# A change to a kernel

A Trainium2 kernel in raw Bass. Each change is traced through the code before it is run; then its result is given, and at the end why.

## The inputs

The reference program's inputs, by name, type and shape:

~~~text
x: float32 [2, 1024, 256]
ctx_1024: float32 [2, 77, 256]
mask_BxS2_bk0: bool [2, 77]
g_xattn: float32 [1]
g_ffn: float32 [1]
L0_xattn_W: float32 [256, 256]
L0_xattn_b: float32 [256]
L0_ffn_w_router: float32 [256, 8]
L0_ffn_fc1_w: float32 [8, 256, 512]
L0_ffn_fc2_w: float32 [8, 256, 256]
L0_ffn_gate_w: float32 [256, 512]
L0_ffn_up_w: float32 [256, 512]
L0_ffn_down_w: float32 [512, 256]
~~~

## The kernel

This version passes the check below. Parts that the changes do not touch are left out, as marked.

~~~python
import concourse.bass as bass
from concourse import mybir
from contextlib import ExitStack
F32 = mybir.dt.float32
F32R = mybir.dt.float32r
BF16 = mybir.dt.bfloat16
I32 = mybir.dt.int32
U8 = mybir.dt.uint8
ALU = mybir.AluOpType
ACT = mybir.ActivationFunctionType
X = mybir.AxisListType.X
P = 128
B, S, D = 2, 1024, 256
J = 77
E, I = 8, 256
F = 512
TOK = B * S
NT = TOK // P
TB = S // P
NG = 8
GT = NT // NG
GN = GT * P
K = D // P
FC = F // P
NS = 4
SN = TOK // NS
ST = SN // P
UNITS = NS * FC
REGION = TOK + P
PAD_ROW = E * REGION
ROW = D + 4
N_TILES = (2 * TOK + E * (P - 1)) // P
NOWHERE = 1.0e6
BIG = 1.0e30
EPS = 1e-5
SCH = 6
WCH = 3 * E
CHUNKS = SCH + WCH
SLOTS = 4
LOADS = 8
SMALL = 2 + K + K * E
NH = 2
HT = NT // NH
IN_A = 7
HELD = 3
U0 = UNITS - HELD
MID = tuple(IN_A + 2 * i for i in range(5))
LAST = tuple(range(CHUNKS - 3, CHUNKS))
LATER = {3: 1, 4: 1, 5: 1, 6: 1, 7: 1, 8: 2, 9: 2, 10: 3, 11: 3}
ORDER = list(range(SCH + 8)) + list(range(SCH + 12, CHUNKS)) + list(range(SCH + 8, SCH + 12))
def build(nc, x, ctx_t, ctx_in, mask, small, W_t, chunks, out):
    rows = nc.dram_tensor("rows", [PAD_ROW + P, ROW], F32).ap()
    parts = nc.dram_tensor("parts", [2 * TOK, D], F32).ap()
    x_v = x.rearrange("b (p t) d -> b p t d", t=TB)
    out_v = out.rearrange("b (p t) d -> b p t d", t=TB)
    parts_v = parts.rearrange("(k b p t) d -> k b p t d", k=2, b=B, t=TB)
    with ExitStack() as ctx:
        here = [16640]
        def at_byte(name, shape, dt, byte):
            return nc.alloc_sbuf_tensor_at(name, shape, dt, offset=byte)
        def sb(name, shape, dt=F32):
            n = 1
            for d in shape[1:]:
                n *= d
            n *= 2 if dt is BF16 else 1 if dt is U8 else 4
            h = at_byte(name, shape, dt, here[0])
            here[0] += (n + 31) // 32 * 32
            return h
        def sem(name):
            return ctx.enter_context(nc.semaphore(name))
# ... lines 71 to 78 left out
        hrows_at = here[0]
        hrows = sb("hrows", [P, NT, ROW])
        ht_hi_at = here[0]
        ht_hi = sb("ht_hi", [P, K, TOK], F32R)
# ... lines 83 to 126 left out
        before = sb("before", [P, P], BF16)
# ... lines 128 to 167 left out
        t_w = sb("t_w", [P, N_TILES], I32)
        t_off = sb("t_off", [P, N_TILES], I32)
        t_offf = sb("t_offf", [P, N_TILES])
        dst_tmp = sb("dst_tmp", [P, N_TILES])
        dst = sb("dst", [P, N_TILES], I32)
        w_t = sb("w_t", [P, N_TILES])
        pad_rows = sb("pad_rows", [P, ROW])
        assert here[0] <= 229376, here[0]
        bank = [ctx.enter_context(nc.psum_tensor(f"bank{i}", [P, 512], F32)) for i in range(8)]
        GU = ((bank[0], bank[1]), (bank[2], bank[3]))
        BD = ((bank[4], bank[7]), (bank[5], bank[6]), (bank[4], bank[7]), (bank[5], bank[6]))
        BP = (bank[1], bank[7])
        M_H, M_Y, M_A, M_X = (bank[0], bank[1]), (bank[4], bank[7]), bank[3], bank[2]
        names = """const_i const_c const_r const_m stats1 mean1 var_first pre1 rstd1 xn_first xn_ready yp_ps yp_r tanh_g tg_half mask_b wr_h wr_l
            xt_ps xt_h xt_l wt_h wt_l y_h y_l xp_ps xp sc_ps sc_in sc_max sc_exp eT_ps eT_h eT_l mt_ps s_inv resid stats2 mean2 pre2 pow2 rstd2 h_ready
            hT_ps ht_h ht_l lg_ps lg_read rt picked rank_ps placed wts low_expert w_sign w_tanh fields slots t_expm scattered pads tb tiles_known
            chunk_h chunk_lp chunk_lv gate_ps up_ps sil prod act_h act_l dn_ps dn_added
            xT_ps xT_h xT_l h1_ps m_sil m_prod aT_ps aT_h aT_l y2_ps y_sb dst_t dst_f w_f
            low_added done last_ps outs""".split()
        s = {n: sem(n) for n in names}
        x_in = [sem(f"x_in{g}") for g in range(NG)]
        small_in, wt_in, yT_in, y_in, mask_in = (sem(n) for n in ("small_in", "wt_in", "yT_in", "y_in", "mask_in"))
        chunk_in = [sem(f"chunk_in{i}") for i in range(CHUNKS // 2)]
        tile_in = [sem(f"tile_in{i}") for i in range(LOADS)]
        part_out = [sem(f"part_out{i}") for i in range(SLOTS)]
        low_in = [sem(f"low_in{g}") for g in range(NS)]
        high_in = [sem(f"high_in{g}") for g in range(NS)]
        def after(eng, name, value):
            if not (isinstance(value, int) and value <= 0):
                eng.wait_ge(s[name], value)
        def bc_mid(ap, n):
            return ap.unsqueeze(1).broadcast_to([ap.shape[0], n, ap.shape[1]])
        def bc_last(ap, n):
            return ap.unsqueeze(2).broadcast_to([ap.shape[0], ap.shape[1], n])
        def at(t3, i):
            return t3[:, bass.ds(i, 1), :].rearrange("p a d -> p (a d)")
        def batch_of(g):
            return g // (NG // B)
        def chunk_bufs(i):
            c = ORDER[i]
            raw_, hi_, lo_ = (sw_raw, sw_hi, sw_lo) if c < SCH else (ew_raw, ew_hi, ew_lo)
            c = c if c < SCH else c - SCH
            return raw_[:, c, :], hi_[:, c, :], lo_[:, c, :]
        def by_pool(i):
            return i < IN_A or i in MID + LAST
        def chunks_at(slot_):
            return 1 if 1 <= slot_ <= IN_A else 0
        def cut_lo(eng, i):
            after(eng, "chunk_h", i + 1)
            raw_, hi_, lo_ = chunk_bufs(i)
            eng.tensor_tensor(out=lo_, in0=raw_, in1=hi_.bitcast(F32), op=ALU.subtract)\
                .then_inc(s["chunk_lp" if by_pool(i) else "chunk_lv"], 1)
        block = ctx.enter_context(nc.Block())
        @block.sync
        def _(sp):
            def load_x(g):
                b, t = g // (NG // B), GT * (g % (NG // B))
                sp.dma_start(acc[:, GT * g:GT * g + GT, :], x_v[b, :, t:t + GT, :]).then_inc(x_in[g], 16)
            sp.dma_start(acc[0:P // 2, 0:GT, :], x_v[0, 0:P // 2, 0:GT, :]).then_inc(x_in[0], 16)
            load_x(1)
            sp.dma_start(sm[:], small).then_inc(small_in, 16)
            sp.dma_start(mrow[:], mask).then_inc(mask_in, 16)
            sp.wait_ge(x_in[0], 32)
            for g in range(2, NG):
                load_x(g)
            for i in range(0, CHUNKS, 2):
                c = ORDER[i]
                to = sw_raw[:, c:c + 2, :] if c < SCH else ew_raw[:, c - SCH:c - SCH + 2, :]
                sp.dma_start(to, chunks[c:c + 2].rearrange("c p n -> p c n")).then_inc(chunk_in[i // 2], 16)
            after(sp, "const_r", 6)
            sp.dma_start(rows[PAD_ROW:PAD_ROW + P, :], pad_rows[:]).then_inc(s["pads"], 16)
            after(sp, "tb", 2)
            for e in range(E):
                c = sp.value_load(cnti[0:1, 0, e:e + 1], min_val=0, max_val=TOK)
                sp.dma_start(rows[bass.ds(c + e * REGION, P), :], pad_rows[:]).then_inc(s["pads"], 16)
            after(sp, "pads", 16 * (E + 1))
            after(sp, "scattered", 16 * 2 * NT)
            after(sp, "tiles_known", 3)
            for t in range(N_TILES):
                after(sp, "xT_ps", t - LOADS + 1)
                after(sp, "w_f", t - LOADS + 1)
                off = sp.value_load(t_off[0:1, t:t + 1], min_val=0, max_val=PAD_ROW)
                sp.dma_start(hrows[:, t % LOADS, :], rows[bass.ds(off, P), :]).then_inc(tile_in[t % LOADS], 16)
            for part, landed, buf in ((0, low_in, low_buf), (1, high_in, high_buf)):
                least = (TOK if part == 0 else 2 * TOK) // P // SLOTS
                n = [sp.value_load(turns_n[0:1, part, p:p + 1], min_val=16 * least, max_val=16 * N_TILES)
                     for p in range(SLOTS)]
                for p in range(SLOTS):
                    sp.wait_ge(part_out[p], n[p])
                for g in range(NS):
                    b, t = g // (NS // B), ST * (g % (NS // B))
                    sp.dma_start(buf[:, ST * g:ST * g + ST, :], parts_v[part, b, :, t:t + ST, :])\
                        .then_inc(landed[g], 16)
            for g in range(NS - 1):
                after(sp, "done", g + 1)
                b, t = g // (NS // B), ST * (g % (NS // B))
                sp.dma_start(out_v[b, :, t:t + ST, :], acc[:, ST * g:ST * g + ST, :]).then_inc(s["outs"], 16)
            after(sp, "dn_added", TOK // P)
            sp.dma_start(out_v[B - 1, :, TB - 2:TB, :], acc[:, NT - 2:NT, :]).then_inc(s["outs"], 16)
            for p in range(SLOTS):
                sp.wait_ge(part_out[p], 16 * ((N_TILES + SLOTS - 1 - p) // SLOTS))
            after(sp, "outs", 16 * (NS + 1))
        @block.gpsimd
        def _(pool):
            pool.memset(ident[:], 0.0).then_inc(s["const_i"], 1)
            pool.memset(half[:], -0.5).then_inc(s["const_m"], 1)
            pool.wait_ge(s["const_i"], 1)
            pool.affine_select(out=ident[:], in_=ident[:], compare_op=ALU.not_equal, fill=1.0, base=0,
                               pattern=[[-1, P]], channel_multiplier=1).then_inc(s["const_i"], 1)
            pool.wait_ge(s["const_m"], 1)
            pre = {"1": 0, "2": 0}
# ... lines 279 to 285 left out
            def rstd_first(g0, g1):
                pool.wait_ge(s["mean1"], g1)
                rstd("1", slice(GT * g0, GT * g1), ve1, mv1, nm1, rs1).then_inc(s["rstd1"], g1 - g0)
# ... lines 289 to 304 left out
            pool.memset(ones[:], 1.0).then_inc(s["const_c"], 1)
            norm_first(1)
            rstd_first(2, 3)
            def constants():
                pool.wait_ge(s["const_c"], 1)
                pool.affine_select(out=before[:], in_=ones[:], compare_op=ALU.is_gt, fill=0.0, base=0,
                                   pattern=[[1, P]], channel_multiplier=-1).then_inc(s["const_c"], 1)
                for t_, step_, n_, base_, by_row in ((e_m8, 1, E, -E, 0), (e_reg, REGION, E, 0, 0),
                                                     (tix, 1, N_TILES, 0, 0), (e9, 1, E + 1, 0, 0),
                                                     (down3, -1, SLOTS, SLOTS - 1, 0)):
                    pool.iota(t_[:], pattern=[[step_, n_]], base=base_, channel_multiplier=by_row,
                              allow_small_or_imprecise_dtypes=True).then_inc(s["const_c"], 1)
                pool.iota(hrows[:, :, D].rearrange("p (b t) -> p b t", b=B), pattern=[[S, B], [1, TB]], base=0,
                          channel_multiplier=TB, allow_small_or_imprecise_dtypes=True).then_inc(s["const_r"], 1)
                pool.memset(pad_rows[:, 0:D], 0.0).then_inc(s["const_r"], 1)
                pool.memset(pad_rows[:, D:D + 1], NOWHERE).then_inc(s["const_r"], 1)
                pool.memset(pad_rows[:, D + 1:ROW], 0.0).then_inc(s["const_r"], 3)
            def weight_fields(h):
                sl = slice(HT * h, HT * h + HT)
                after(pool, "tg_half", 2)
                after(pool, "w_tanh", h + 1)
                pool.tensor_scalar(hrows[:, sl, D + 2], wsm[:, 3, sl], tgh[:, 0:1], tgh[:, 0:1], ALU.mult, ALU.add)\
                    .then_inc(s["fields"], 1)
                pool.tensor_scalar(hrows[:, sl, D + 3], wsm[:, 3, sl], tgh[:, 1:2], None, ALU.mult)\
                    .then_inc(s["fields"], 1)
            def scatter(h, n0, n1):
                if n0 == 0:
                    after(pool, "h_ready", HT * (h + 1))
                    after(pool, "fields", 2 * (h + 1))
                    after(pool, "low_expert", h + 1)
                    after(pool, "const_r", 6)
                    after(pool, "slots", h + 1)
                for n in range(n0, n1):
                    k, i = n % 2, n // 2
                    pool.indirect_dma_start(
                        out=rows, out_offset=bass.IndirectOffsetOnAxis(ap=slot[:, h, k, i:i + 1], axis=0),
                        in_=hrows[:, HT * h + i, :], in_offset=None, bounds_check=PAD_ROW - 1, oob_is_err=False,
                    ).then_inc(s["scattered"], 16)
            done = 0
# ... lines 344 to 384 left out
        def _(a):
# ... lines 386 to 389 left out
            def hi(out_, in_, name):
                return a.activation(out_, in_, ACT.Identity).then_inc(s[name], 1)
            def cut_hi(i):
                a.wait_ge(chunk_in[i // 2], 16)
                if i == IN_A:
                    after(a, "mt_ps", NG)
                if i == CHUNKS - 4:
                    after(a, "tiles_known", 3)
                hi(chunk_bufs(i)[1], chunk_bufs(i)[0], "chunk_h")
# ... lines 399 to 403 left out
            def cut_context():
                a.wait_ge(y_in, 16)
                after(a, "tanh_g", 1)
                a.activation(y_hi[:], y_raw[:], ACT.Identity, scale=tg[0:J, 0:1]).then_inc(s["y_h"], 1)
            def context_relu():
                after(a, "yp_ps", 1)
                for o in range(K):
                    a.activation(yp[:, o, :], bank[5][:, o * B * J:(o + 1) * B * J], ACT.Relu, bias=bcol[:, o:o + 1])\
                        .then_inc(s["yp_r"], 1)
            def copy_xt(g):
                after(a, "xt_ps", g + 1)
                after(a, "xp_ps", K * (g - 1))
                hi(xt_hi[g % 2][:].rearrange("p k n -> p (k n)"), bank[0][:], "xt_h")
            def project_relu(g):
                after(a, "sc_ps", g - 1)
                for o in range(K):
                    after(a, "xp_ps", K * g + o + 1)
                    a.activation(xp[g % 2][:, o, :], BP[o][:, 0:GN], ACT.Relu, bias=bcol[:, o:o + 1])\
                        .then_inc(s["xp"], 1)
            def softmax_exp(g):
                after(a, "sc_max", g + 1)
                for j in range(GT):
                    i = GT * g + j
                    a.activation(s_in[g % 2][:, j, :], s_in[g % 2][:, j, :], ACT.Exp, bias=s_max[:, i:i + 1],
                                 accum_out=s_sum[:, i:i + 1]).then_inc(s["sc_exp"], 1)
            def copy_eT(g):
                after(a, "eT_ps", g + 1)
                after(a, "mt_ps", g - 1)
                hi(eT_hi[g % 2][:], bank[3][0:J, 0:GN], "eT_h")
            def norm_second(g):
                after(a, "rstd2", g + 1)
                for j in range(GT):
                    i = GT * g + j
                    a.activation(hrows[:, i, 0:D], acc[:, i, :], ACT.Identity, bias=nb2[:, i:i + 1],
                                 scale=rs2[:, i:i + 1]).then_inc(s["h_ready"], 1)
            def turn_h(g):
                after(a, "hT_ps", g + 1)
                hi(ht_hi[:, :, g * GN:(g + 1) * GN], bank[5][:].rearrange("p (k n) -> p k n", k=K), "ht_h")
            def silu(n):
                after(a, "gate_ps", n + 1)
                after(a, "act_l", n - 1)
                a.activation(act[:, n % 2, :], GU[n % 2][0][:], ACT.Silu).then_inc(s["sil"], 1)
            def silu_hi(n):
                after(a, "prod", n + 1)
                after(a, "dn_ps", n - 1)
                hi(act_hi[:, n % 2, :], act[:, n % 2, :], "act_h")
            def weight_tanh(h):
                sl = slice(HT * h, HT * h + HT)
                after(a, "wts", 3 * (h + 1))
                a.activation(wsm[:, 3, sl], wsm[:, 2, sl], ACT.Tanh).then_inc(s["w_tanh"], 1)
            done = 0
            copy_xt(0)
            context_relu()
            cut_context()
            for t in range(NG):
                if t > 4:
                    norm_second(t - 3)
                if t == 4:
                    turn_h(0)
                if 0 <= t - 1:
                    softmax_exp(t - 1)
                project_relu(t)
                if t == 4:
                    norm_second(1)
                if t <= 3:
                    copy_xt(t + 1)
                if 0 <= t - 1:
                    copy_eT(t - 1)
                if t == 3:
                    norm_second(0)
                if 4 <= t < NG - 1:
                    copy_xt(t + 1)
                if 0 <= t - 4:
                    turn_h(t - 3)
                for i in range(done, done + chunks_at(t)):
                    cut_hi(i)
                done += chunks_at(t)
            norm_second(NG - 3)
            turn_h(NG - 3)
            softmax_exp(NG - 1)
            copy_eT(NG - 1)
            weight_tanh(0)
            silu(0)
            norm_second(NG - 2)
            silu(1)
            silu_hi(0)
            turn_h(NG - 2)
            silu_hi(1)
            norm_second(NG - 1)
            silu(2)
            turn_h(NG - 1)
            silu_hi(2)
            i = IN_A
            for n in range(3, U0 - 1):
                if n == 5:
                    weight_tanh(1)
                silu(n)
                more = 3 if n < 8 else 2
                for j in range(i, i + more):
                    cut_hi(j)
                i += more
                silu_hi(n)
            def m_x(t, p):
                after(a, "xT_ps", t + 1)
                after(a, "h1_ps", t - 1)
                hi(m_xt_hi[:, p, :], M_X[:, 0:D], "xT_h")
            def m_silu(t, p):
                after(a, "h1_ps", t + 1)
                after(a, "aT_ps", t - 1)
                a.activation(act[:, p, 0:I], M_H[p][:, 0:I], ACT.Silu).then_inc(s["m_sil"], 1)
            def m_a(t, p):
                after(a, "aT_ps", t + 1)
                after(a, "y2_ps", t - 1)
                hi(act_hi[:, p, 0:I], M_A[:, 0:I], "aT_h")
            def m_y(t, p):
                after(a, "y2_ps", t + 1)
                after(a, "w_f", t + 1)
                if t >= SLOTS:
                    a.wait_ge(part_out[t % SLOTS], 16 * (t // SLOTS))
                a.activation(y_out[:, t % SLOTS, :], M_Y[p][:, 0:D], ACT.Identity, scale=w_t[:, t:t + 1])\
                    .then_inc(s["y_sb"], 1)
            silu(U0 - 1)
# ... lines 526 to 550 left out
            after(a, "dn_added", TOK // P - 2)
            a.dma_start(out_v[B - 1, :, TB - ST:TB - 2, :], acc[:, NT - ST:NT - 2, :]).then_inc(s["outs"], 16)
        @block.vector
        def _(v):
            TT, TS, STT = v.tensor_tensor, v.tensor_scalar, v.scalar_tensor_tensor
            def lo(out_, in_, hi_, name):
                return TT(out_, in_, hi_.bitcast(F32), ALU.subtract).then_inc(s[name], 1)
            def stats_first(g):
                v.wait_ge(x_in[g], 16 if g else 32)
                for j in range(GT):
                    v.bn_stats(st1[:, GT * g + j, :], acc[:, GT * g + j, :]).then_inc(s["stats1"], 1)
                v.wait_ge(s["stats1"], GT * g + GT)
                for j in range(GT):
                    ins = v.bn_aggr(mv1[:, GT * g + j, :], st1[:, GT * g + j, :])
                ins.then_inc(s["mean1"], 1)
            def softmax_in(g):
                after(v, "sc_ps", g + 1)
                after(v, "eT_ps", g - 1)
                TT(s_in[g % 2][:], bank[2][:, 0:GT * J].rearrange("p (t j) -> p t j", t=GT),
                   bc_mid(mbias[:, batch_of(g), :], GT), ALU.add).then_inc(s["sc_in"], 1)
                after(v, "sc_in", g + 1)
                v.tensor_reduce(s_max[:, GT * g:GT * g + GT], s_in[g % 2][:], X, ALU.max, negate=True)\
                    .then_inc(s["sc_max"], 1)
            def softmax_out(g):
                sl = slice(GT * g, GT * g + GT)
                after(v, "sc_exp", GT * (g + 1))
                v.reciprocal(s_inv[:, sl], s_sum[:, sl]).then_inc(s["s_inv"], 1)
            def residual(g):
                after(v, "mt_ps", g + 1)
                after(v, "s_inv", g + 1)
                for j in range(GT):
                    i = GT * g + j
                    STT(out=acc[:, i, :], in0=bank[4][:, j * D:j * D + D], scalar=s_inv[:, i:i + 1], in1=acc[:, i, :],
                        op0=ALU.mult, op1=ALU.add).then_inc(s["resid"], 1)
            def stats_second(g):
                for j in range(GT):
                    after(v, "resid", GT * g + j + 1)
                    v.bn_stats(st2[:, GT * g + j, :], acc[:, GT * g + j, :]).then_inc(s["stats2"], 1)
                after(v, "stats2", GT * g + GT)
                for j in range(GT):
                    ins = v.bn_aggr(mv2[:, GT * g + j, :], st2[:, GT * g + j, :])
                ins.then_inc(s["mean2"], 1)
            def turn_x(g):
                after(v, "xt_h", g + 1)
                lo(xt_lo[g % 2][:].rearrange("p k n -> p (k n)"), bank[0][:],
                   xt_hi[g % 2][:].rearrange("p k n -> p (k n)"), "xt_l")
            def turn_e(g):
                after(v, "eT_h", g + 1)
                lo(eT_lo[g % 2][:], bank[3][0:J, 0:GN], eT_hi[g % 2][:], "eT_l")
            def turn_h(g):
                after(v, "ht_h", g + 1)
                sl = slice(g * GN, (g + 1) * GN)
                lo(ht_lo[:, :, sl], bank[5][:].rearrange("p (k n) -> p k n", k=K), ht_hi[:, :, sl], "ht_l")
            def product(n):
                after(v, "sil", n + 1)
                after(v, "up_ps", n + 1)
                TT(act[:, n % 2, :], act[:, n % 2, :], GU[n % 2][1][:], ALU.mult).then_inc(s["prod"], 1)
            def product_lo(n):
                after(v, "act_h", n + 1)
                after(v, "dn_ps", n - 1)
                lo(act_lo[:, n % 2, :], act[:, n % 2, :], act_hi[:, n % 2, :], "act_l")
# ... lines 612 to 659 left out
            def second_choice(h):
                sl = slice(HT * h, HT * h + HT)
                then(STT(out=lg[:], in0=oh[:, 0], scalar=-BIG, in1=lg[:], op0=ALU.mult, op1=ALU.add))
                top(h, 1)
                TT(pick[:, sl, :], oh[:, 0], oh[:, 1], ALU.add).then_inc(s["picked"], 1)
            def weigh(h):
                sl = slice(HT * h, HT * h + HT)
                after(v, "picked", h + 1)
                TT(wsm[:, 0, sl], idx[:, 0, sl], idx[:, 1, sl], ALU.is_lt).then_inc(s["wts"], 1)
                TT(wsm[:, 1, sl], mx[:, 0, sl], mx[:, 1, sl], ALU.subtract).then_inc(s["wts"], 1)
                TT(hrows[:, sl, D + 1], idx[:, 0, sl], idx[:, 1, sl], ALU.min).then_inc(s["low_expert"], 1)
                after(v, "wts", 3 * h + 2)
                STT(out=wsm[:, 2, sl], in0=wsm[:, 0, sl], scalar=-0.5, in1=wsm[:, 1, sl], op0=ALU.add, op1=ALU.mult)\
                    .then_inc(s["wts"], 1)
            def slots(h, ps):
                after(v, "rank_ps", h + 1)
                rk = ps[:, 0:HT * E].rearrange("p (t e) -> p t e", e=E)
                TT(place[:], rk, bc_mid(e_reg[:], HT), ALU.add).then_inc(s["placed"], 1)
                after(v, "placed", h + 1)
                then(TT(q[:].rearrange("p k t e -> p k (t e)"), oh[:].rearrange("p k t e -> p k (t e)"),
                        bc_mid(place[:].rearrange("p t e -> p (t e)"), 2), ALU.mult))
                then(v.tensor_reduce(slotf[:], q[:], X, ALU.add))
                v.tensor_copy(slot[:, h], slotf[:]).then_inc(s["slots"], 1)
            def cut_later(u):
                mine = [i for i in range(IN_A, CHUNKS) if i not in MID + LAST]
                first = sum(m for w, m in LATER.items() if w < u)
                for i in mine[first:first + LATER.get(u, 0)]:
                    cut_lo(v, i)
                    after(v, "chunk_lv", mine.index(i) + 1)
            turn_x(1)
            after(v, "mask_b", 1)
            for t in range(1, NG):
                softmax_in(t - 1)
                if 2 <= t:
                    residual(t - 2)
                if 0 <= t - 2:
                    stats_second(t - 2)
                if t == 4:
                    turn_h(0)
                if t == 1:
                    after(v, "y_h", 1)
                    STT(out=y_lo[:], in0=y_raw[:], scalar=tg[0:J, 0:1], in1=y_hi[:].bitcast(F32), op0=ALU.mult,
                        op1=ALU.subtract).then_inc(s["y_l"], 1)
                    stats_first(4)
                if t == NG - 1:
                    after(v, "const_c", 7)
                    read_logits(0)
                softmax_out(t - 1)
                if t == 2:
                    stats_first(5)
                if t <= 2:
                    turn_x(t + 1)
                if t == NG - 1:
                    first_choice(0)
                turn_e(t - 1)
                if 3 <= t < NG - 1:
                    turn_x(t + 1)
                if t == 3:
                    stats_first(6)
                if t == 4:
                    stats_first(7)
                if 0 <= t - 4:
                    turn_h(t - 3)
            softmax_in(NG - 1)
            second_choice(0)
            weigh(0)
            turn_e(NG - 1)
            turn_h(NG - 3)
            slots(0, bank[7])
            residual(NG - 2)
            stats_second(NG - 2)
            softmax_out(NG - 1)
            product(0)
            residual(NG - 1)
            stats_second(NG - 1)
            product_lo(0)
            product(1)
            turn_h(NG - 2)
            product_lo(1)
            product(2)
            turn_h(NG - 1)
            product_lo(2)
            read_logits(1)
            first_choice(1)
            product(3)
            second_choice(1)
            product_lo(3)
            cut_later(3)
            weigh(1)
            product(4)
            cut_later(4)
            slots(1, bank[5])
            v.tensor_copy(cnt[:], bank[5][:, HT * E:(HT + 1) * E]).then_inc(s["tb"], 1)
            product_lo(4)
            product(5)
            add_down(0)
            cut_later(5)
            product_lo(5)
            n["tb"] = 1
            v.wait_ge(s["tb"], 1)
# ... lines 760 to 799 left out
            def m_x(t, p):
                after(v, "xT_h", t + 1)
                lo(m_xt_lo[:, p, :], M_X[:, 0:D], m_xt_hi[:, p, :], "xT_l")
            def m_dst(t):
# ... lines 804 to 808 left out
                after(v, "dst_t", t + 1)
                TT(dst[:, t:t + 1], dst_tmp[:, t:t + 1], hrows[:, i, D:D + 1], ALU.add).then_inc(s["dst_f"], 1)
                STT(out=w_t[:, t:t + 1], in0=dst_tmp[:, t:t + 1], scalar=hrows[:, i, D + 3:D + 4],
                    in1=hrows[:, i, D + 2:D + 3], op0=ALU.mult, op1=ALU.add).then_inc(s["w_f"], 1)
            def m_prod(t, p):
                after(v, "m_sil", t + 1)
                TT(act[:, p, 0:I], act[:, p, 0:I], M_H[p][:, I:2 * I], ALU.mult).then_inc(s["m_prod"], 1)
            def m_a(t, p):
                after(v, "aT_h", t + 1)
                lo(act_lo[:, p, 0:I], M_A[:, 0:I], act_hi[:, p, 0:I], "aT_l")
            product(U0 - 1)
            m_x(0, 0)
            product_lo(U0 - 1)
            m_x(1, 1)
            m_dst(0)
            m_prod(0, 0)
            m_x(2, 0)
            add_down(NS - 2)
            m_prod(1, 1)
            m_a(0, 0)
# ... lines 829 to 838 left out
            def add_low(g):
                sl = slice(ST * g, ST * g + ST)
                v.wait_ge(low_in[g], 16)
                after(v, "dn_added", ST * min(g + 1, NS - 1))
                TT(acc[:, sl, :], acc[:, sl, :], low_buf[:, sl, :], ALU.add).then_inc(s["low_added"], 1)
            def add_high(g):
                sl = slice(ST * g, ST * g + ST)
                v.wait_ge(high_in[g], 16)
                after(v, "low_added", g + 1)
                TT(acc[:, sl, :], acc[:, sl, :], high_buf[:, sl, :], ALU.add).then_inc(s["done"], 1)
            add_low(0)
            add_low(1)
            add_low(2)
            product(U0)
            add_low(3)
            product_lo(U0)
            product(U0 + 1)
            product_lo(U0 + 1)
            add_high(0)
            product(U0 + 2)
            add_high(1)
            product_lo(U0 + 2)
            add_high(2)
            add_high(3)
            after(v, "done", NS)
            add_down(NS - 1)
        @block.tensor
        def _(pe):
            both = lambda h, l, *ix: (h[ix], l[ix])
            full_ = slice(None)
            def mm3(ps, lhs, rhs, n, first=True, last=True, lone=True):
                i, total, ins = 0, 3 * n, None
                for k in range(n):
                    (lh, ll), (rh, rl) = lhs(k), rhs(k)
                    for a, b in ((lh, rh), (lh, rl), (ll, rh)):
                        ins = pe.matmul(ps, a, b, start=first and i == 0, stop=last and i == total - 1,
                                        skip_group_check=not lone)
                        i += 1
                return ins
            def project_context():
                pe.wait_ge(wt_in, 16)
                pe.wait_ge(yT_in, 16)
                for o in range(K):
                    for k in range(K):
                        ins = pe.matmul(bank[5][:, o * B * J:(o + 1) * B * J], wt[:, k, o * P:o * P + P], yT[:, k, :],
                                        start=k == 0, stop=k == K - 1)
                ins.then_inc(s["yp_ps"], 1)
            def turn_x(g):
                after(pe, "xn_first", GT)
                after(pe, "xn_ready", GT * g)
                after(pe, "xt_l", g)
                for k in range(K):
                    for j in range(GT):
                        ins = pe.transpose(bank[0][:, k * GN + j * P:k * GN + j * P + P],
                                           xn[g % 2][:, j, k * P:(k + 1) * P], ident[:])
                ins.then_inc(s["xt_ps"], 1)
            def project(g):
                after(pe, "wt_l", 1)
                after(pe, "xt_h", g + 1)
                after(pe, "xp", K * g)
                for i, (w_, x_) in enumerate(((wt_hi, xt_hi), (wt_lo, xt_hi), (wt_hi, xt_lo))):
                    if i == 2:
                        after(pe, "xt_l", g + 1)
                    for o in range(K):
                        for k in range(K):
                            ins = pe.matmul(BP[o][:, 0:GN], w_[:, k, o * P:o * P + P], x_[g % 2][:, k, :],
                                            start=i == 0 and k == 0, stop=i == 2 and k == K - 1, skip_group_check=True)
                        if i == 2:
                            ins.then_inc(s["xp_ps"], 1)
            def scores(g):
                after(pe, "xp", K * (g + 1))
                after(pe, "yp_r", K)
                after(pe, "sc_in", g)
                b = batch_of(g)
                for j in range(GT):
                    for k in range(K):
                        ins = pe.matmul(bank[2][:, j * J:(j + 1) * J], xp[g % 2][:, k, j * P:j * P + P],
                                        yp[:, k, b * J:(b + 1) * J], start=k == 0, stop=k == K - 1)
                ins.then_inc(s["sc_ps"], 1)
            def turn_e(g):
                after(pe, "sc_exp", GT * (g + 1))
                after(pe, "eT_l", g)
                for j in range(GT):
                    ins = pe.transpose(bank[3][0:J, j * P:(j + 1) * P], s_in[g % 2][:, j, :], ident[:])
                ins.then_inc(s["eT_ps"], 1)
            def matched(g):
                after(pe, "y_l", 1)
                after(pe, "eT_l", g + 1)
                after(pe, "resid", GT * g)
                b = batch_of(g)
                for j in range(GT):
                    ins = mm3(bank[4][:, j * D:j * D + D],
                              lambda k: both(eT_hi[g % 2], eT_lo[g % 2], full_, slice(j * P, j * P + P)),
                              lambda k: both(y_hi, y_lo, full_, b, full_), 1)
                ins.then_inc(s["mt_ps"], 1)
            def turn_h(g):
                after(pe, "h_ready", GT * (g + 1))
                after(pe, "yp_r", K)
                after(pe, "ht_l", g)
                for k in range(K):
                    for j in range(GT):
                        ins = pe.transpose(bank[5][:, k * GN + j * P:k * GN + j * P + P],
                                           hrows[:, GT * g + j, k * P:(k + 1) * P], ident[:])
                ins.then_inc(s["hT_ps"], 1)
            def router(g):
                after(pe, "ht_l", g + 1)
                for j in range(GT):
                    i = GT * g + j
                    at_ = i * 2 * E
                    for k in range(K):
                        pe.matmul(bank[6][:, at_:at_ + 2 * E], ht_hi[:, k, i * P:(i + 1) * P], wr[:, k, :],
                                  start=k == 0, stop=False, skip_group_check=True)
                        ins = pe.matmul(bank[6][:, at_:at_ + E], ht_lo[:, k, i * P:(i + 1) * P], wr[:, k, 0:E],
                                        start=False, stop=k == K - 1, skip_group_check=True)
                ins.then_inc(s["lg_ps"], 1)
# ... lines 954 to 961 left out
            def rank_first(ps):
                after(pe, "picked", 1)
                rank_in_tile(0, ps)
                for j in range(HT - 1):
                    ins = rank_past(0, ps, j)
                ins.then_inc(s["rank_ps"], 1)
            def shared_in(ps, n, c, name):
                g, f = n // FC, n % FC
                mm3(ps[:], lambda k: both(sw_hi, sw_lo, full_, c + k, slice(f * P, f * P + P)),
                    lambda k: both(ht_hi, ht_lo, full_, k, slice(g * SN, (g + 1) * SN)), K).then_inc(s[name], 1)
            def gate(n):
                after(pe, "ht_l", (SN // GN) * (n // FC + 1))
                after(pe, "chunk_lp", 4)
                after(pe, "prod", n - 1)
                shared_in(GU[n % 2][0], n, 0, "gate_ps")
            def up(n):
                shared_in(GU[n % 2][1], n, 2, "up_ps")
            def gate_up(n):
                gate(n)
                up(n)
            def gate_up_down(n, m):
                g, f = n // FC, n % FC
                e, b = m // FC, m % FC
                after(pe, "ht_l", (SN // GN) * (g + 1))
                after(pe, "prod", n - 1)
                fs, gs = slice(f * P, f * P + P), slice(g * SN, (g + 1) * SN)
                gate_to, up_to = GU[n % 2]
                rest = [(k, x_, y_) for k in range(K) for x_, y_ in ((sw_hi, ht_hi), (sw_hi, ht_lo), (sw_lo, ht_hi))]
                if n == 5:
                    after(pe, "picked", NH)
                for i, (k, x_, y_) in enumerate(rest):
                    ins = pe.matmul(gate_to[:], x_[:, k, fs], y_[:, k, gs], start=i == 0, stop=i == len(rest) - 1,
                                    skip_group_check=True)
                    if i == len(rest) - 1:
                        ins.then_inc(s["gate_ps"], 1)
                    if n == 5:
                        if i == 0:
                            rank_in_tile(1, bank[5])
                        for j in range(3 * i, min(3 * i + 3, NT)):
                            ins = rank_past(1, bank[5], j)
                if n == 5:
                    ins.then_inc(s["rank_ps"], 1)
                after(pe, "act_l", m + 1)
                down_may_write(e, b)
                for i, (k, x_, y_) in enumerate(rest):
                    ins = pe.matmul(up_to[:], x_[:, 2 + k, fs], y_[:, k, gs], start=i == 0, stop=i == len(rest) - 1,
                                    skip_group_check=True)
                    if i == len(rest) - 1:
                        ins.then_inc(s["up_ps"], 1)
                    for j2 in (2 * i, 2 * i + 1):
                        j, way = j2 // 3, j2 % 3
                        a_, w_ = ((act_hi, sw_hi), (act_hi, sw_lo), (act_lo, sw_hi))[way]
                        ins = pe.matmul(BD[e][j // 2][:, (j % 2) * D:(j % 2) * D + D], a_[:, m % 2, j * P:j * P + P],
                                        w_[:, 4 + b // 2, (b % 2) * D:(b % 2) * D + D],
                                        start=b == 0 and j % 2 == 0 and way == 0, stop=b == FC - 1 and way == 2,
                                        skip_group_check=True)
                ins.then_inc(s["dn_ps"], 1)
            def down_may_write(g, f):
                if f == 0 and g == 1:
                    after(pe, "tb", 1)
                elif f == 0:
                    after(pe, "dn_added", ST * (g - 1))
            def down(n):
                g, f = n // FC, n % FC
                after(pe, "chunk_lp", SCH)
                after(pe, "act_l", n + 1)
                down_may_write(g, f)
                for j in range(ST):
                    ins = mm3(BD[g][j // 2][:, (j % 2) * D:(j % 2) * D + D],
                              lambda k: both(act_hi, act_lo, full_, n % 2, slice(j * P, j * P + P)),
                              lambda k: both(sw_hi, sw_lo, full_, 4 + f // 2, slice((f % 2) * D, (f % 2) * D + D)),
                              1, first=f == 0 and j % 2 == 0, last=f == FC - 1, lone=False)
                    if n == UNITS - 1 and j % 2 == 1:
                        ins.then_inc(s["last_ps"], 1)
                if n < UNITS - 1:
                    ins.then_inc(s["dn_ps"], 1)
            after(pe, "const_i", 2)
            for _ in range(14):
                pe.matmul(bank[2][:, 0:P], ident[:], ident[:], start=True, stop=True)
            project_context()
            turn_x(0)
            for t in range(NG):
                if 0 <= t - 1:
                    scores(t - 1)
                if 2 <= t:
                    matched(t - 2)
                if t == 4:
                    turn_h(0)
                if t == NG - 1:
                    router(t - 4)
                project(t)
                if t + 1 < NG:
                    turn_x(t + 1)
                if 0 <= t - 1 < 4:
                    turn_e(t - 1)
                if 4 <= t:
                    turn_h(t - 3)
                if 4 <= t - 1:
                    turn_e(t - 1)
                if t == 4:
                    after(pe, "wr_l", 1)
                if 0 <= t - 4 and t < NG - 1:
                    router(t - 4)
            gate(0)
            scores(NG - 1)
            matched(NG - 2)
            turn_h(NG - 3)
            up(0)
            turn_e(NG - 1)
            after(pe, "lg_read", 1)
            router(NG - 4)
            after(pe, "const_c", 2)
            rank_first(bank[7])
            gate(1)
            router(NG - 3)
            matched(NG - 1)
            up(1)
            gate(2)
            turn_h(NG - 2)
            up(2)
            router(NG - 2)
            turn_h(NG - 1)
            after(pe, "resid", NT)
            after(pe, "placed", 1)
            down(0)
            router(NG - 1)
            for n in range(3, U0 - 1):
                gate_up_down(n, n - 2)
            def m_turn_x(t, p):
                i = t % LOADS
                pe.wait_ge(tile_in[i], 16 * (t // LOADS + 1))
                after(pe, "xT_l", t)
                for k in range(K):
                    ins = pe.transpose(M_X[:, k * P:(k + 1) * P], hrows[:, i, k * P:(k + 1) * P], ident[:])
                ins.then_inc(s["xT_ps"], 1)
            def expert_of(t):
                return nc.values_load(t_w[0:1, bass.ds(t, 1)], engines=(mybir.EngineType.PE,), min_val=0,
                                      max_val=E - 1, skip_runtime_bounds_check_because="t_w is held to 0..E-1")
            def weights(e, c, lo_, hi_):
                return tuple(at(w, 3 * e + c)[:, lo_:hi_] for w in (ew_hi, ew_lo))
            def m_up(t, p, e):
                after(pe, "xT_l", t + 1)
                after(pe, "m_prod", t - 1)
                mm3(M_H[p][:], lambda k: both(m_xt_hi, m_xt_lo, full_, p, slice(k * P, k * P + P)),
                    lambda k: weights(e, k, 0, 512), K).then_inc(s["h1_ps"], 1)
            def m_turn_a(t, p):
                after(pe, "m_prod", t + 1)
                after(pe, "aT_l", t)
                for k in range(K):
                    ins = pe.transpose(M_A[:, k * P:(k + 1) * P], act[:, p, k * P:(k + 1) * P], ident[:])
                ins.then_inc(s["aT_ps"], 1)
            def m_down(t, p, e):
                after(pe, "aT_l", t + 1)
                after(pe, "y_sb", t - 1)
                mm3(M_Y[p][:, 0:D], lambda k: both(act_hi, act_lo, full_, p, slice(k * P, k * P + P)),
                    lambda k: weights(e, 2, k * D, k * D + D), K).then_inc(s["y2_ps"], 1)
            after(pe, "slots", NH)
            after(pe, "tb", 1)
            gate_up(U0 - 1)
# ... lines 1121 to 1131 left out
            m_turn_x(2, 0)
            down(U0 - 1)
            after(pe, "prod", U0)
            e.append(expert_of(1))
# ... lines 1136 to 1139 left out
            m_up(2, 0, e[2])
            after(pe, "dn_added", ST * 3)
            for t in range(2, N_TILES):
                p = t % 2
# ... lines 1144 to 1146 left out
                m_down(t - 2, p, e[t - 2])
                if t + 1 < N_TILES:
                    e.append(expert_of(t + 1))
                    m_up(t + 1, 1 - p, e[t + 1])
            m_turn_a(N_TILES - 1, (N_TILES - 1) % 2)
            for t in (N_TILES - 2, N_TILES - 1):
                m_down(t, t % 2, e[t])
            after(pe, "aT_l", N_TILES)
            gate_up(U0)
            after(pe, "m_prod", N_TILES)
            gate_up(U0 + 1)
            down(U0)
            gate_up(U0 + 2)
            down(U0 + 1)
            down(U0 + 2)
def kernel(**inputs):
    import numpy as _np
    import concourse.bacc as _bacc
    from concourse import mybir as _mybir
    from concourse.bass_utils import run_bass_kernel_spmd as _run
    get = lambda name: _np.ascontiguousarray(inputs[name])
    nc = _bacc.Bacc("TRN2", target_bir_lowering=False, num_devices=1)
    ctx = get("ctx_1024")
    by_part = lambda a: a.reshape(a.shape[0] // P, P, -1).transpose(1, 0, 2)
    small = _np.concatenate([
        _np.broadcast_to(get("g_xattn").reshape(1, 1), (P, 1)), _np.broadcast_to(get("g_ffn").reshape(1, 1), (P, 1)),
        get("L0_xattn_b").reshape(K, P).T, by_part(get("L0_ffn_w_router")).reshape(P, K * E)], axis=1)
    up = lambda a: a.reshape(-1, P, 512)
    down = lambda a: a.reshape(-1, 2, P, D).transpose(0, 2, 1, 3).reshape(-1, P, 512)
    fc1, fc2 = get("L0_ffn_fc1_w"), get("L0_ffn_fc2_w")
    ew = _np.concatenate([fc1.reshape(E, K, P, 512), down(fc2).reshape(E, 1, P, 512)], axis=1).reshape(WCH, P, 512)
    arrays = {
        "x": get("x"),
        "ctx_t": by_part(ctx.transpose(2, 0, 1).reshape(D, B * J)),
        "ctx": ctx.transpose(1, 0, 2),
        "mask": _np.broadcast_to(get("mask_BxS2_bk0")[None], (P, B, J)),
        "small": small,
        "W_t": by_part(get("L0_xattn_W").T),
        "chunks": _np.concatenate([up(get("L0_ffn_gate_w")), up(get("L0_ffn_up_w")), down(get("L0_ffn_down_w")), ew]),
    }
    arrays = {f"in_{name}": _np.ascontiguousarray(a) for name, a in arrays.items()}
    args = [nc.dram_tensor(name, a.shape, _mybir.dt.from_np(a.dtype), kind="ExternalInput").ap()
            for name, a in arrays.items()]
    args.append(nc.dram_tensor("out_0", (2, 1024, 256), _mybir.dt.float32, kind="ExternalOutput").ap())
    build(nc, *args)
    r = _run(nc, [arrays], core_ids=[0])
    return r.results[0]["out_0"]
~~~

## The check

Each version is built for the chip and then run in the instruction-level simulator with its race detector on. The run must end, and the outputs must be finite and agree with the reference within bounds. A version can fail by a data race, a semaphore race, a deadlock, NaN or inf, wrong values, a read of memory that it has not written, or a refusal by the build. The simulator fills memory that was never written with NaN and refuses most reads of bytes that still belong to an earlier tile.

## Change 1, to the kernel above

~~~diff
--- before.py
+++ after.py
@@ -42,18 +42,18 @@
 NH = 2
 HT = NT // NH
 IN_A = 7
-HELD = 3
+HELD = 2
 U0 = UNITS - HELD
 MID = tuple(IN_A + 2 * i for i in range(5))
 LAST = tuple(range(CHUNKS - 3, CHUNKS))
-LATER = {3: 1, 4: 1, 5: 1, 6: 1, 7: 1, 8: 2, 9: 2, 10: 3, 11: 3}
+LATER = {3: 1, 4: 1, 5: 1, 6: 1, 7: 1, 8: 1, 9: 2, 10: 2, 11: 2, 12: 3}
 ORDER = list(range(SCH + 8)) + list(range(SCH + 12, CHUNKS)) + list(range(SCH + 8, SCH + 12))
 def build(nc, x, ctx_t, ctx_in, mask, small, W_t, chunks, out):
     rows = nc.dram_tensor("rows", [PAD_ROW + P, ROW], F32).ap()
     parts = nc.dram_tensor("parts", [2 * TOK, D], F32).ap()
     x_v = x.rearrange("b (p t) d -> b p t d", t=TB)
     out_v = out.rearrange("b (p t) d -> b p t d", t=TB)
-    parts_v = parts.rearrange("(k b p t) d -> k b p t d", k=2, b=B, t=TB)
+    parts_v = parts.rearrange("(k g p t) d -> k g p t d", k=2, g=NS, t=ST)
     with ExitStack() as ctx:
         here = [16640]
         def at_byte(name, shape, dt, byte):
@@ -177,7 +177,7 @@
         GU = ((bank[0], bank[1]), (bank[2], bank[3]))
         BD = ((bank[4], bank[7]), (bank[5], bank[6]), (bank[4], bank[7]), (bank[5], bank[6]))
         BP = (bank[1], bank[7])
-        M_H, M_Y, M_A, M_X = (bank[0], bank[1]), (bank[4], bank[7]), bank[3], bank[2]
+        M_H, M_Y, M_A, M_X = (bank[2], bank[3]), (bank[4], bank[7]), bank[1], bank[0]
         names = """const_i const_c const_r const_m stats1 mean1 var_first pre1 rstd1 xn_first xn_ready yp_ps yp_r tanh_g tg_half mask_b wr_h wr_l
             xt_ps xt_h xt_l wt_h wt_l y_h y_l xp_ps xp sc_ps sc_in sc_max sc_exp eT_ps eT_h eT_l mt_ps s_inv resid stats2 mean2 pre2 pow2 rstd2 h_ready
             hT_ps ht_h ht_l lg_ps lg_read rt picked rank_ps placed wts low_expert w_sign w_tanh fields slots t_expm scattered pads tb tiles_known
@@ -255,8 +255,7 @@
                 for p in range(SLOTS):
                     sp.wait_ge(part_out[p], n[p])
                 for g in range(NS):
-                    b, t = g // (NS // B), ST * (g % (NS // B))
-                    sp.dma_start(buf[:, ST * g:ST * g + ST, :], parts_v[part, b, :, t:t + ST, :])\
+                    sp.dma_start(buf[:, ST * g:ST * g + ST, :], parts_v[part, g])\
                         .then_inc(landed[g], 16)
             for g in range(NS - 1):
                 after(sp, "done", g + 1)
@@ -314,8 +313,8 @@
                                                      (down3, -1, SLOTS, SLOTS - 1, 0)):
                     pool.iota(t_[:], pattern=[[step_, n_]], base=base_, channel_multiplier=by_row,
                               allow_small_or_imprecise_dtypes=True).then_inc(s["const_c"], 1)
-                pool.iota(hrows[:, :, D].rearrange("p (b t) -> p b t", b=B), pattern=[[S, B], [1, TB]], base=0,
-                          channel_multiplier=TB, allow_small_or_imprecise_dtypes=True).then_inc(s["const_r"], 1)
+                pool.iota(hrows[:, :, D].rearrange("p (g t) -> p g t", g=NS), pattern=[[SN, NS], [1, ST]], base=0,
+                          channel_multiplier=ST, allow_small_or_imprecise_dtypes=True).then_inc(s["const_r"], 1)
                 pool.memset(pad_rows[:, 0:D], 0.0).then_inc(s["const_r"], 1)
                 pool.memset(pad_rows[:, D:D + 1], NOWHERE).then_inc(s["const_r"], 1)
                 pool.memset(pad_rows[:, D + 1:ROW], 0.0).then_inc(s["const_r"], 3)
@@ -456,15 +455,11 @@
             context_relu()
             cut_context()
             for t in range(NG):
-                if t > 4:
-                    norm_second(t - 3)
-                if t == 4:
-                    turn_h(0)
+                if 4 <= t:
+                    turn_h(t - 4)
                 if 0 <= t - 1:
                     softmax_exp(t - 1)
                 project_relu(t)
-                if t == 4:
-                    norm_second(1)
                 if t <= 3:
                     copy_xt(t + 1)
                 if 0 <= t - 1:
@@ -473,17 +468,18 @@
                     norm_second(0)
                 if 4 <= t < NG - 1:
                     copy_xt(t + 1)
-                if 0 <= t - 4:
-                    turn_h(t - 3)
+                if 4 <= t:
+                    norm_second(t - 3)
                 for i in range(done, done + chunks_at(t)):
                     cut_hi(i)
                 done += chunks_at(t)
             norm_second(NG - 3)
-            turn_h(NG - 3)
             softmax_exp(NG - 1)
+            turn_h(NG - 4)
             copy_eT(NG - 1)
             weight_tanh(0)
             silu(0)
+            turn_h(NG - 3)
             norm_second(NG - 2)
             silu(1)
             silu_hi(0)
@@ -498,7 +494,7 @@
                 if n == 5:
                     weight_tanh(1)
                 silu(n)
-                more = 3 if n < 8 else 2
+                more = 3 if n < 6 else 2
                 for j in range(i, i + more):
                     cut_hi(j)
                 i += more
@@ -690,12 +686,12 @@
             after(v, "mask_b", 1)
             for t in range(1, NG):
                 softmax_in(t - 1)
+                if 4 <= t:
+                    turn_h(t - 4)
                 if 2 <= t:
                     residual(t - 2)
                 if 0 <= t - 2:
                     stats_second(t - 2)
-                if t == 4:
-                    turn_h(0)
                 if t == 1:
                     after(v, "y_h", 1)
                     STT(out=y_lo[:], in0=y_raw[:], scalar=tg[0:J, 0:1], in1=y_hi[:].bitcast(F32), op0=ALU.mult,
@@ -718,15 +714,14 @@
                     stats_first(6)
                 if t == 4:
                     stats_first(7)
-                if 0 <= t - 4:
-                    turn_h(t - 3)
             softmax_in(NG - 1)
             second_choice(0)
             weigh(0)
+            residual(NG - 2)
+            turn_h(NG - 4)
             turn_e(NG - 1)
+            slots(0, bank[7])
             turn_h(NG - 3)
-            slots(0, bank[7])
-            residual(NG - 2)
             stats_second(NG - 2)
             softmax_out(NG - 1)
             product(0)
@@ -848,16 +843,14 @@
                 TT(acc[:, sl, :], acc[:, sl, :], high_buf[:, sl, :], ALU.add).then_inc(s["done"], 1)
             add_low(0)
             add_low(1)
+            product(U0)
             add_low(2)
-            product(U0)
+            product_lo(U0)
+            add_high(0)
+            product(U0 + 1)
             add_low(3)
-            product_lo(U0)
-            product(U0 + 1)
             product_lo(U0 + 1)
-            add_high(0)
-            product(U0 + 2)
             add_high(1)
-            product_lo(U0 + 2)
             add_high(2)
             add_high(3)
             after(v, "done", NS)
@@ -1036,28 +1029,26 @@
                 if n < UNITS - 1:
                     ins.then_inc(s["dn_ps"], 1)
             after(pe, "const_i", 2)
-            for _ in range(14):
+            for _ in range(10):
                 pe.matmul(bank[2][:, 0:P], ident[:], ident[:], start=True, stop=True)
+            turn_x(0)
             project_context()
-            turn_x(0)
             for t in range(NG):
                 if 0 <= t - 1:
                     scores(t - 1)
                 if 2 <= t:
                     matched(t - 2)
-                if t == 4:
-                    turn_h(0)
+                if 4 <= t:
+                    turn_h(t - 4)
+                project(t)
                 if t == NG - 1:
                     router(t - 4)
-                project(t)
-                if t + 1 < NG:
+                if t < 4 and t + 1 < NG:
                     turn_x(t + 1)
-                if 0 <= t - 1 < 4:
+                if 0 <= t - 1:
                     turn_e(t - 1)
-                if 4 <= t:
-                    turn_h(t - 3)
-                if 4 <= t - 1:
-                    turn_e(t - 1)
+                if 4 <= t and t + 1 < NG:
+                    turn_x(t + 1)
                 if t == 4:
                     after(pe, "wr_l", 1)
                 if 0 <= t - 4 and t < NG - 1:
@@ -1065,27 +1056,31 @@
             gate(0)
             scores(NG - 1)
             matched(NG - 2)
-            turn_h(NG - 3)
+            turn_h(NG - 4)
             up(0)
             turn_e(NG - 1)
             after(pe, "lg_read", 1)
-            router(NG - 4)
             after(pe, "const_c", 2)
             rank_first(bank[7])
             gate(1)
+            router(NG - 4)
+            turn_h(NG - 3)
+            after(pe, "eT_l", NG)
+            up(1)
             router(NG - 3)
             matched(NG - 1)
-            up(1)
             gate(2)
             turn_h(NG - 2)
             up(2)
-            router(NG - 2)
-            turn_h(NG - 1)
             after(pe, "resid", NT)
             after(pe, "placed", 1)
             down(0)
+            router(NG - 2)
+            turn_h(NG - 1)
+            down(1)
             router(NG - 1)
-            for n in range(3, U0 - 1):
+            gate_up(3)
+            for n in range(4, U0 - 1):
                 gate_up_down(n, n - 2)
             def m_turn_x(t, p):
                 i = t % LOADS
@@ -1156,9 +1151,7 @@
             after(pe, "m_prod", N_TILES)
             gate_up(U0 + 1)
             down(U0)
-            gate_up(U0 + 2)
             down(U0 + 1)
-            down(U0 + 2)
 def kernel(**inputs):
     import numpy as _np
     import concourse.bacc as _bacc
~~~

### Trace

**Step 1. The diff, in order.**
- `HELD` 3 to 2, so U0 goes from 13 to 14. `LATER` gets a key 12.
- `parts_v` is split (k g p t), with g=NS, t=ST. The iota into `hrows[:, :, D]` and the `low_buf`/`high_buf` loads change to match.
- `M_H` moves to banks 2,3, `M_A` to 1, `M_X` to 0.
- ACT: `turn_h`, `norm_second` order; `more` limit 8 to 6.
- DVE: `turn_h`, `residual`, `slots` order; tail order, `product(U0 + 2)` gone.
- PE: 10 warm-up matmuls, `turn_x(0)` before `project_context`, router/turn_h/turn_x order, added `down(1)`, `gate_up(3)` and a wait on `eT_l`; loop from 4; tail without unit U0+2.

**Step 2. Counts.** UNITS = 16 and CHUNKS = 30. ACT cuts 7 chunks in its first loop. For n=3..12 it cuts 3·3 + 7·2 = 23, total 30. The Vector list is 8,10,12,14,16..26, 15 chunks; `LATER` sums to 6·1 + 3·2 + 3 = 15. Chunk order: u=3 takes 8 (ACT n=3 cuts 7..9); u=8 takes 17 (n=6 cuts 16,17); u=12 takes 24,25,26 (cut at n=10, 11). No Vector cut runs ahead of its unit's ACT cut. The loop calling `cut_later` for u≥6 is left out.

**Step 3. Row mapping.** The iota gives g·512 + 4p + t, largest 1536+508+3 = 2047, unique per token. `parts_v[part, g]` reads row part·2048 + g·512 + 4p + t into `buf[:, 4g+t]`. Both ends agree, and the acc tile index is 4g+t as well. The x and out layouts need not match, since parts is internal. Each load is [128,4,256] as before.

**Step 4. turn_h completeness.** PE: t=4..7 gives 0..3, then 4, 5, 6, 7. ACT and DVE give the same sequence. `norm_second`: 0 at t=3, 1..4 at t=4..7, then 5, 6, 7. Every increment count is kept.

**Step 5. Can the main loop lock up?** At t=4 ACT begins with `turn_h(0)`, needing hT_ps 1. PE reaches it after scores(3) and matched(2), whose inputs come from t=3; h_ready 2 comes from `norm_second(0)` at ACT t=3, and rstd2 1 from DVE stats at t=2 through the Pool. DVE then does softmax_in(3), turn_h(0). PE does project(4), turn_e(3), turn_x(5); ACT and DVE likewise handle eT before xt for t≥4. At t=7 DVE waits in `read_logits(0)` for router(3), now after project(7). project(7) needs xt_l 8 and xp 14, both from t=6; router(3) needs ht_l 4, from DVE `turn_h(3)`, which precedes read_logits. No cycle. The bodies of read_logits and the Pool schedule are left out.

**Step 6. After the loop.** PE: gate(0), scores(7), matched(6), turn_h(4), up(0), turn_e(7), rank_first, gate(1), router(4), turn_h(5), up(1).
- turn_h(4): h_ready 10 from ACT t=7. ACT does norm_second(5), softmax_exp(7), turn_h(4), copy_eT(7); DVE does residual(6), turn_h(4), turn_e(7), slots(0), turn_h(5). turn_e(7) follows turn_h(4) everywhere.
- rank_first needs picked 1, set before these DVE waits.
- turn_h(5): h_ready 12 from norm_second(5); ACT's comes after silu(0), whose gate_ps 1 is already given.
- turn_h(6): h_ready 14 needs stats_second(6), on DVE after turn_h(5). It proceeds.
- down(0): resid 16 needs matched(7), earlier on PE; act_l 1 needs silu_hi(0), after silu(1), whose gate is issued.
- turn_h(7): norm_second(7) follows silu_hi(1), which needs product(1), hence up(1): issued. down(1): act_l 2 from product_lo(1), before product(2). router(7): ht_l 8 follows product(2), with up(2) issued.

**Step 7. Do moved blocks lose a bank guard?** up(1) writes bank 3, still read by copy_eT(7) and turn_e(7). Formerly matched(7) came first with `after(pe, "eT_l", g + 1)`; now the added `after(pe, "eT_l", NG)` closes it. gate(1) writes bank 2 after picked 1, and second_choice follows softmax_in(7) on DVE. router(4) writes bank 6 after `lg_read`. down(0) and down(1) write banks 4,7 after resid 16 and placed 1. In down(1) f=1, so `first` is false and nothing is cleared; the Trainium skill's PSUM page says a start clears the whole bank's bits, and here that happens only at f=0, j=0 and 2 in separate banks.

**Step 8. Units 3 to 12.** gate_up(3): prod 2 protects banks 2,3. silu_hi(3) needs dn_ps 2, which down(0), down(1) give. gate_up_down(4,2) takes act_l 3. At n=5, picked 2 comes after product(3) on DVE. At n=6, m=4 writes banks 5,6 after tb 1. The last trip is (12,10), leaving downs 11, 12, 13; the lines holding 11 and 12 are left out, but the lead of two is the same as with U0=13.

**Step 9. Expert phase banks and buffers.** Unit 13 uses GU[1], banks 2,3, which are now `M_H`; unit 12 uses 0,1, now `M_X`, `M_A`. Formerly unit 12 sat on M_H and unit 11 on the others, so the roles swap together. m_up(0) waits xT_l 1, and m_x(0) follows product(13) on DVE, so unit 13's banks are free. Does parity of `act` break? Unit 13 holds act[1]; m_silu(1) writes it only after m_up(1), whose `expert_of(1)` follows down(13) with act_l 14. m_silu(0) writes act[0], last read by product_lo(12), before product(13). Closed.

**Step 10. Tail.** gate_up(14) writes banks 0,1 after aT_l N_TILES; xT_l is past. gate_up(15) writes 2,3 after m_prod N_TILES. N_TILES=39; the last tile uses act[0], as does unit 14: m_turn_a(38) and m_down(38) precede gate_ps 15, and the tensor page says MATMULs complete in program order. product_lo(15) wants dn_ps 14, given by down(13). down(15) raises `last_ps` twice.

Does `add_high(0)` before product(15) lock? High loads need part_out for the tiles; PE issues all m_down before gate_up(14). Only an ACT m_y placed after silu_hi(15) would lock. The ACT tail is left out, as is whether it names units up to U0+2 or loops to UNITS; no printed line shows a fault.

**Step 11. Weighing.** No fault follows from the printed lines. The riskiest access is up(1) into bank 3, closed by the added `eT_l` wait; next is the act/bank parity of unit 13, closed by xT_l and act_l. The residue is the unseen ACT tail. The forecast is a pass.

Verdict before the run: it passes the check (chance of passing: 82 in 100).

### Result

The version passed the check. It also gave the right result on a Trainium2 chip.

## Why change 1 passed

A near version failed with a data race:

~~~text
PsumBankConflict: PSUM bank conflict (core 0): PE WRITE(bank3) and the earlier Activation READ(bank3) both use PSUM bank 3, partitions 0-31, and nothing orders them: the earlier instruction is Activation instruction #82 and engine PE is only synchronized with Activation instructions through #81.
Prior Instruction I-1661 : ACT Activation wait:S[mt_ps]>=6 out=[dt.float32r@eT_hi1_81_set:[[256, 77], [1, 256]]] in=[dt.float32@bank3_set:[[512, 77], [1, 256]], 0, 1, 0] func=ActivationFunctionType.Identity  update:S[eT_h]++1
[cut]
~~~

From that version to this one (the hunks that bear on the fault; 8 others are left out):

~~~diff
--- before.py
+++ after.py
@@ -1069,4 +1066,5 @@
             router(NG - 4)
             turn_h(NG - 3)
+            after(pe, "eT_l", NG)
             up(1)
             router(NG - 3)
~~~

The weak place is the reordered tail on PE. `up(1)` writes bank 3 through `GU[1][1]`, and the last score transpose still sits there for `copy_eT(7)` on ACT and `turn_e(7)` on DVE. In the earlier kernel `matched(NG - 1)` stood before `up(1)`, and its `after(pe, "eT_l", g + 1)` waited for 8. The change moves `matched(NG - 1)` behind `up(1)`, so the new `after(pe, "eT_l", NG)` takes over. `eT_l` 8 comes from DVE's subtract, which itself waits for `eT_h` 8, so both readers of bank 3 have finished.

The near version lacks that wait. Its message names the ACT read I-1661, with `S[mt_ps]>=6` and output `eT_hi1`; both fit `copy_eT(7)` (7 - 1 = 6, 7 % 2 = 1). The PE write to bank 3 is likely `up(1)`. PE knew ACT through #81, likely `turn_h(4)`, which `router(NG - 4)` reaches through `ht_l` 5; `copy_eT(7)` follows it directly.

The deciding rule is in the message: two engines used one bank and the same partitions with nothing ordering them. The Trainium skill's PSUM page agrees: two engines on one bank and quadrant at once raise a collision error. The near version on a chip: not run.

The trace in hindsight. The forecast was right. Step 7 decided it: it found that `up(1)` lost the wait formerly supplied by `matched(7)` and named the added `eT_l` wait as its replacement, which is the very line the near version lacks. The recount holds: 30 chunks cut by ACT, 15 by Vector, 39 tiles, downs 11, 12 and 13 left after the loop.

Parts of steps 2, 5, 8, 9 and 10 rested on left-out lines: the `cut_later` calls for later units, `read_logits` and the Pool's order, the downs 11 and 12, the first expert tiles, and the ACT tail. The pass shows that those lines did not deadlock or race for this input; it does not show their text.

To carry over. When a block is moved later on TensorE, list the waits it carried for the blocks that now run before it. For each of these, check that every reader of the PSUM bank it writes is still waited for.
